# A change to a kernel

A Trainium2 kernel in raw Bass. Each change is traced through the code before it is run; then its result is given, and at the end why.

## The inputs

From the reference program:

~~~python
kernel_name = 'mk_xattn_ffn_d2_seqx_r8_6fc798'
~~~

The reference program's inputs, by name, type and shape:

~~~text
x: float32 [4, 512, 128]
ctx_1024: float32 [4, 77, 128]
mask_Bx1xSxS2_fk0: float32 [4, 1, 512, 77]
L0_xattn_Wq: float32 [128, 128]
L0_xattn_bq: float32 [128]
L0_xattn_Wk: float32 [128, 128]
L0_xattn_bk: float32 [128]
L0_xattn_Wv: float32 [128, 128]
L0_xattn_bv: float32 [128]
L0_xattn_Wo: float32 [128, 128]
L0_xattn_bo: float32 [128]
L0_ffn_wqkv: float32 [2, 128, 1536]
L0_ffn_q_scale: float32 [2, 64]
L0_ffn_k_scale: float32 [2, 64]
L0_ffn_wo: float32 [2, 512, 128]
L0_ffn_ln_g: float32 [2, 128]
L0_ffn_ln_b: float32 [2, 128]
L0_ffn_w1: float32 [2, 128, 682]
L0_ffn_b1: float32 [2, 682]
L0_ffn_w2: float32 [2, 341, 128]
L0_ffn_b2: float32 [2, 128]
L1_xattn_Wq: float32 [128, 128]
L1_xattn_bq: float32 [128]
L1_xattn_Wk: float32 [128, 128]
L1_xattn_bk: float32 [128]
L1_xattn_Wv: float32 [128, 128]
L1_xattn_bv: float32 [128]
L1_xattn_Wo: float32 [128, 128]
L1_xattn_bo: float32 [128]
L1_ffn_ln1_w: float32 [128]
L1_ffn_ln1_b: float32 [128]
L1_ffn_ln2_w: float32 [128]
L1_ffn_ln2_b: float32 [128]
L1_ffn_Wqkv: float32 [128, 384]
L1_ffn_bqkv: float32 [384]
L1_ffn_Wo: float32 [128, 128]
L1_ffn_bo: float32 [128]
L1_ffn_gate_W: float32 [128, 8]
L1_ffn_fc1_w: float32 [8, 512, 128]
L1_ffn_fc1_b: float32 [8, 512]
L1_ffn_fc2_w: float32 [8, 128, 512]
L1_ffn_fc2_b: float32 [8, 128]
~~~

## The kernel

This version passes the check below. Parts that the changes do not touch are left out, as marked.

~~~python
from contextlib import ExitStack
import concourse.bass as bass
from concourse import mybir
from concourse.alu_op_type import AluOpType as ALU
F32 = mybir.dt.float32
ACT = mybir.ActivationFunctionType
X_AXIS = mybir.AxisListType.X
P = 128
BATCH, SEQ, CTX = 4, 512, 77
STREAMS = 2
TURN, USE = 2, 3
TILES = SEQ // P
HEADS, HD = 16, 8
LAYERS, LHEADS, LHD, WIN = 2, 8, 64, 64
PAIRS = LHEADS // 2
VN = 96
VW = (LHEADS - 1) * (LHD + 1) + VN + 1
HID = 341
EXPERTS, FFN = 8, 512
FC = FFN // P
EXPERT_SLOTS = 4
TOPK = 6
HALF = SEQ // 2
SCALE = float(HD) ** -0.5
QK_SCALE = 8.0
EPS = 1e-5
NEG = -1e15
SENTINEL = -3.0e38
REPLACED = -3.3e38
WEIGHTS = (
    [("aq", P), ("ak", P), ("av", P), ("ao", 4 * P), ("abq", 1), ("abk", 1), ("abv", P), ("abo", P)]
    + [(f"{n}{l}", LHD) for l in range(LAYERS) for n in ("qs", "ks")]
# ... lines 33 to 38 left out
CONSTS = [("ident", P), ("nident", P), ("headmask", HEADS), ("ind", HEADS), ("nind", HEADS), ("local", 2 * P),
          ("causal", SEQ), ("rot", TILES * 2 * 2 * LHD), ("dft", TILES * SEQ), ("idft", TILES * SEQ)]
def columns(parts):
    at, out = 0, {}
    for name, n in parts:
        out[name] = (at, at + n)
        at += n
    return out, at
WCOL, WTOTAL = columns(WEIGHTS)
CCOL, CTOTAL = columns(CONSTS)
STAY = WCOL["qkv0"][0]
LAYER_COLS = WCOL["qkv1"][0] - STAY
PLACES = [max(LAYER_COLS, 2 * TILES * SEQ, EXPERT_SLOTS * 2 * FFN), max(LAYER_COLS, WTOTAL - WCOL["ln1w"][0])]
CAUSAL_UNITS = [(t, list(range(h, h + n))) for t, n in enumerate((4, 2, 1, 1)) for h in range(0, HEADS, n)]
LAST_UNIT = [max(u for u, (t, _) in enumerate(CAUSAL_UNITS) if t == tile) for tile in range(TILES)]
class Ring:
    def __init__(self, sem, name, banks):
        self.banks = banks
        self.full = [sem(f"{name}_full{i}") for i in range(len(banks))]
        self.free = [sem(f"{name}_free{i}") for i in range(len(banks))]
        self.at = {}
    def reused(self):
        s, n = len(self.at) % len(self.banks), len(self.at) // len(self.banks)
        return (self.free[s], n) if n else None
    def take(self, key):
        assert key not in self.at, key
        i = len(self.at)
        self.at[key] = (i % len(self.banks), i // len(self.banks))
        return self.bank(key)
    def bank(self, key):
        return self.banks[self.at[key][0]]
    def filled(self, key):
        s, n = self.at[key]
        return self.full[s], n + 1
    def emptied(self, key):
        s, n = self.at[key]
        return self.free[s], n + 1
    def fill(self, key):
        return self.full[self.at[key][0]]
    def empty(self, key):
        return self.free[self.at[key][0]]
class Marks:
    def __init__(self, sem, name, keys):
        self.sem = sem(name)
        self.n = {k: i + 1 for i, k in enumerate(keys)}
    def done(self, key):
        return self.sem, self.n[key]
NA, ND = 4 * TILES, len(CAUSAL_UNITS)
class Stream:
    def __init__(self, index, sem, sb, psum):
# ... lines 89 to 93 left out
        self.maskb = sb("maskb" + s, [P, TILES, CTX])
        normal = sb("normal" + s, [P, 2, 512])
        self.ntok = normal[:, 0, :].rearrange("p (t d) -> p t d", t=TILES)
        self.nT = normal[:, 1, :]
        self.hT = sb("hT" + s, [P, SEQ])
        self.QT = sb("QT" + s, [P, SEQ])
        self.probs = sb("probs" + s, [P, 2, 512])
        self.probsT = sb("probsT" + s, [P, 2, 512])
        region = sb("region" + s, [P, REGION])
        def part(at, *shape, rows=P):
            n = 1
            for d in shape:
                n *= d
            assert at + n <= REGION
            flat = region[0:rows, at:at + n]
            if len(shape) == 1:
                return flat
            if len(shape) == 2:
                return flat.rearrange("p (a b) -> p a b", a=shape[0])
            return flat.rearrange("p (a b c) -> p a b c", a=shape[0], b=shape[1])
        self.kTmA = part(0, HEADS, CTX)
        self.kA = part(1280, CTX)
        self.vA = part(1408, HEADS, 32)
        self.kTmD = part(0, HEADS, SEQ)
        self.vD = part(HEADS * SEQ, TILES, HEADS, 32)
        self.kD = self.nT_free = normal[:, 0, :]
        self.recip = normal[:, 0, :]
        self.oP = self.hT[:].rearrange("p (j q) -> p j q", j=4)
        kz, qz, vz = LHEADS * (WIN + SEQ), PAIRS * SEQ, TILES * VW
        self.kTz = part(0, LHEADS, WIN + SEQ)
        self.qT = part(kz, PAIRS, SEQ)
        self.oT = self.qT
        self.hidB = part(kz, 3, SEQ)
        self.vnat = part(kz + qz, TILES, VW)
        self.vmix = part(kz + qz + vz, TILES, VW)
        n = LHEADS * (LHD + 1)
        self.vnat_heads = self.vnat[:, :, 0:n].rearrange("p t (h d) -> p t h d", h=LHEADS)
        self.vmix_heads = self.vmix[:, :, 0:n].rearrange("p t (h d) -> p t h d", h=LHEADS)
        self.sq = self.probsT[:]
        self.t1 = [self.probs[:], sb("turned_qk" + s, [P, 2, 512])[:]]
        self.t2 = normal[:]
        self.o8 = normal[:, 0, :]
        self.gl = self.probs[:]
        self.p1, self.p2, self.wf, self.wx, self.of = (part(512 * i, 512) for i in range(5))
        self.kvtok = part(2560, 2 * P)
        self.ktok, self.vtok = part(2560, P), part(2560 + P, P)
        self.corr = sb("corr" + s, [HEADS, SEQ + 2])
        self.rep = sb("rep" + s, [HEADS, SEQ + 2])
        self.ew = sb("ew" + s, [HEADS, SEQ])
        self.G = sb("G" + s, [P, 4, HEADS])
        self.top = sb("top" + s, [HEADS, 24])
        self.hid = region[:, 0:2 * FC * SEQ].rearrange("p (a c n) -> p a c n", a=2, c=FC)
        self.logit = sb("logit" + s, [P, TILES, 16])
        self.lrep = sb("lrep" + s, [P, TILES, 16])
        self.gtop = sb("gtop" + s, [P, TILES, 8])
        self.gtwo = sb("gtwo" + s, [P, TILES, 8])
        self.gex = sb("gex" + s, [P, TILES, 8])
        self.gsum = sb("gsum" + s, [P, TILES])
        self.gates = sb("gates" + s, [P, TILES, 8])
        self.gT = self.QT[0:EXPERTS, :]
        self.stats = sb("stats" + s, [P, TILES, 6])
# ... lines 155 to 159 left out
        self.mx = sb("mx" + s, [P, 2, 4])
        self.nm = sb("nm" + s, [P, 2, 4])
        self.rden = sb("rden" + s, [P, 2, 4])
        self.S = Ring(sem, "scores" + s, [psum(f"psS{s}_{i}")[:] for i in range(2)])
        self.T = Ring(sem, "turned" + s, [psum("psT" + s)[:]])
        self.M = Ring(sem, "products" + s, [psum("psM" + s)[:]])
        LT = [(l, t) for l in range(LAYERS) for t in range(TILES)]
        LNS = ["A", "B", ("F", 0), ("F", 1), "C", "D0", "D1", "D2"]
        UNITS = [("A", u) for u in range(NA)] + [("B", l, u) for l in range(LAYERS) for u in range(2 * TILES)] \
            + [("D", u) for u in range(ND)]
        def marks(name, keys):
            return Marks(sem, name + s, keys)
        self.stats_ready = marks("stats_ready", LNS)
        self.rstd_ready = marks("rstd_ready", LNS)
        self.normed = marks("normed", LNS)
        self.maxima = marks("maxima", UNITS)
        self.centered = marks("centered", [("A", u) for u in range(NA)])
        self.exps = marks("exps", UNITS)
        AD = [(k, t) for k in "AD" for t in range(TILES)]
        self.reciprocals = marks("reciprocals", AD)
        self.prepared = marks("prepared", ["A kv", "D k"])
        self.masked_keys = marks("masked_keys", ["D"])
        self.cleared = marks("cleared", ["B", "D"])
        self.ones = marks("ones", ["B"])
        self.squares = marks("squares", [(l, t, j) for l, t in LT for j in range(2)])
        self.sums = marks("sums", LT)
        self.norms = marks("norms", LT)
        self.turns_added = marks("turns_added", LT)
        self.rotated = marks("rotated", LT)
        self.biased = marks("biased", ["A", ("B", 0), ("B", 1), "C", "D"])
        self.ffn_added = marks("ffn_added", ["B"])
        self.spectra = marks("spectra", ["C qk", "C vw"])
        self.peak = marks("peak", ["C", "D"])
        self.selection_exps = marks("selection_exps", ["C", "D"])
        self.selection = marks("selection", ["C", "D"])
        self.finished = marks("finished", ["D"])
        self.mask_scaled = marks("mask_scaled", ["A"])
        self.x_in = sem("x_in" + s)
        self.ctx_in = sem("ctx_in" + s)
        self.mask_in = sem("mask_in" + s)
        self.x_out = sem("x_out" + s)
REGION = LHEADS * (WIN + SEQ) + PAIRS * SEQ + 2 * TILES * VW
steps_seen = {}
def program(nc, x_dram, ctxT_dram, mask_dram, weights_dram, experts_dram, consts_dram, out_dram, last_stage="D"):
    with ExitStack() as stack:
        sems = []
        def sem(name):
            s = stack.enter_context(nc.semaphore(name))
            sems.append(s)
            return s
        def sb(name, shape):
            return stack.enter_context(nc.sbuf_tensor(name, shape, F32))
        def psum(name):
            return stack.enter_context(nc.psum_tensor(name, [P, 512], F32))
# ... lines 214 to 217 left out
        def w(name, rows=P):
            a, b = WCOL[name]
            for first, buffer in ((WCOL["ln1w"][0], place[1]), (WCOL["qkv1"][0], place[1]), (STAY, place[0]), (0, wt)):
                if a >= first:
                    return buffer[0:rows, a - first:b - first]
        def c(name, rows=P):
            a, b = CCOL[name]
            return cs[0:rows, a:b]
        ident = c("ident")
        dft, idft = (place[0][:, i * TILES * SEQ:(i + 1) * TILES * SEQ].rearrange("p (t f) -> p t f", t=TILES) for i in range(2))
        experts = place[0][:, 0:EXPERT_SLOTS * 2 * FFN].rearrange("p (s n) -> p s n", s=EXPERT_SLOTS)
        rot_base = c("rot").rearrange("p (t q a d) -> p t q a d", t=TILES, q=2, a=2)
        rot = [sb("rot", [P, TILES, 2, 2, LHD])[:], rot_base]
        streams = [Stream(i, sem, sb, psum) for i in range(STREAMS)]
        dve_chain = sem("dve_chain")
        pool_chain = sem("pool_chain")
        expert_in = [sem(f"expert_in{i}") for i in range(EXPERT_SLOTS)]
        layer_in = [sem(f"layer_in{l}") for l in range(LAYERS)]
        fourier_in = sem("fourier_in")
        causal_in = sem("causal_in")
        batch_sems = list(sems)
        weights_in = sem("weights_in")
        consts_in = sem("consts_in")
        set_up = sem("set_up")
        def alternate(engine, stream_program):
            lanes = [stream_program(st) for st in streams]
            names = [[] for _ in streams]
            while any(lane is not None for lane in lanes):
                for i in range(STREAMS):
                    if lanes[i] is None:
                        continue
                    try:
                        names[i].append(next(lanes[i]))
                    except StopIteration:
                        lanes[i] = None
            assert steps_seen.setdefault("steps", names[0]) == names[0] == names[1], engine
        with nc.Block() as block:
            @block.sync
            def _(sp):
                sp.dma_start(cs[:], consts_dram[:, 0:CCOL["dft"][0]]).then_inc(consts_in, 16)
                sp.dma_start(wt[:], weights_dram[:, 0:STAY]).then_inc(weights_in, 16)
            @block.vector
            def _(dve):
                v = nc.vector
                v.memset(mhalf[:], -0.5)
                for st in streams:
                    v.memset(st.kTz.rearrange("p a b -> p (a b)")[:, 0:1], 0.0)
                    v.memset(st.vnat.rearrange("p a b -> p (a b)"), 0.0)
                    v.memset(st.vmix.rearrange("p a b -> p (a b)"), 0.0)
                    v.memset(st.probsT[:], 0.0)
                    v.memset(st.small[:], 0.0)
                    v.memset(st.corr[:, SEQ:SEQ + 2], SENTINEL)
                    v.memset(st.top[:, 8 + TOPK:16], SENTINEL)
                    v.memset(st.logit[:, :, 8:16], SENTINEL)
                    v.memset(st.gtwo[:, :, 2:8], SENTINEL)
            @block.gpsimd
            def _(pool):
# ... lines 275 to 277 left out
                for l in range(LAYERS):
                    for j, name in enumerate(("qs", "ks")):
                        s = w(f"{name}{l}")
                        g.tensor_tensor(rot[l][:, :, j, 0, :], rot_base[:, :, j, 0, :],
                                        s[:, None, :].broadcast_to([P, TILES, LHD]), ALU.mult)
                        for o, i in ((0, 32), (32, 0)):
                            last = g.tensor_tensor(rot[l][:, :, j, 1, o:o + 32], rot_base[:, :, j, 1, o:o + 32],
                                                   s[:, None, i:i + 32].broadcast_to([P, TILES, 32]), ALU.mult)
                    last.then_inc(set_up, 1)
                    pool.wait_ge(set_up, l + 1)
        with nc.Fori(0, BATCH // STREAMS) as round_no:
            with nc.Block() as block:
                @block.tensor
                def _(pe):
                    def reuse(ring):
                        before = ring.reused()
                        if before:
                            pe.wait_ge(*before)
                    def turn(st, key, source, rows=P, cols=P, n=TILES, at=P):
                        reuse(st.T)
                        bank = st.T.take(key)
                        for i in range(n):
                            last = nc.tensor.transpose(bank[0:cols, i * at:i * at + rows], source(i), ident[0:rows, 0:rows])
                        last.then_inc(st.T.fill(key), 1)
                    def product(st, key, terms, rows=P, cols=SEQ, ring=None):
                        ring = ring or st.M
                        reuse(ring)
                        bank = ring.take(key)
                        for i, (lhsT, rhs) in enumerate(terms):
                            last = nc.tensor.matmul(bank[0:rows, 0:cols], lhsT, rhs, start=(i == 0), stop=(i == len(terms) - 1))
                        last.then_inc(ring.fill(key), 1)
                    def tokens(st, key, terms, cols=P):
                        reuse(st.M)
                        bank = st.M.take(key)
                        for t in range(TILES):
                            pairs = terms(t)
                            for i, (lhsT, rhs) in enumerate(pairs):
                                last = nc.tensor.matmul(bank[:, t * cols:(t + 1) * cols], lhsT, rhs,
                                                        start=(i == 0), stop=(i == len(pairs) - 1))
                        last.then_inc(st.M.fill(key), 1)
                    def tile(buf, t):
                        return buf[:, t * P:(t + 1) * P]
                    def stream_program(st):
# ... lines 321 to 334 left out
                        pe.wait_ge(*M.emptied("A q"))
                        pe.wait_ge(*st.prepared.done("A kv"))
                        wo = w("ao").rearrange("p (j d) -> p j d", j=4)
                        for i in range(NA + 4):
                            if TURN <= i < NA + TURN:
                                u = i - TURN
                                pe.wait_ge(*st.exps.done(("A", u)))
                                turn(st, ("A p", u), lambda n: st.probs[:, u % 2, n * CTX:(n + 1) * CTX], cols=CTX)
                            if i < NA:
                                t, g = divmod(i, 4)
                                product(st, ("A s", i), [(tile(st.QT, t), st.kTmA[:, 4 * g:4 * g + 4, :].rearrange("p h k -> p (h k)"))],
                                        cols=4 * CTX, ring=S)
                            if USE <= i < NA + USE:
# ... lines 348 to 356 left out
                                if g == 3:
                                    last.then_inc(M.fill(("A o", t)), 1)
                            if i >= 4 + USE and i % 4 == USE % 4:
                                t = (i - 4 - USE) // 4
                                pe.wait_ge(*M.emptied(("A o", t)))
# ... lines 362 to 469 left out
                        def spectrum(key, plus, minus, cols):
                            reuse(M)
                            bank = M.take(key)
                            for i in range(4):
                                f = (i % 2) * P
                                p, second = (st.p1, plus) if i < 2 else (st.p2, minus)
                                for n, rhs in enumerate((plus, second)):
                                    last = nc.tensor.matmul(bank[:, i * cols:(i + 1) * cols], p[:, n * HALF + f:n * HALF + f + P],
                                                            rhs, start=(n == 0), stop=(n == 1))
                            last.then_inc(M.fill(key), 1)
                        pe.wait_ge(*st.spectra.done("C qk"))
                        spectrum("C g", c("ind"), c("nind"), HEADS)
                        yield "C g"
                        pe.wait_ge(*M.emptied("C g"))
                        product(st, "C corr", [(st.G[:, i, :], idft[:, i, :]) for i in range(4)], rows=HEADS)
                        yield "C corr"
                        product(st, "C vf", [(st.vtok, dft[:, 0, :])])
                        yield "C vf"
                        pe.wait_ge(*st.selection.done("C"))
                        turn(st, "C w", lambda t: st.ew[:, t * P:(t + 1) * P], rows=HEADS, at=HEADS)
                        yield "C w"
                        pe.wait_ge(*T.emptied("C w"))
# ... lines 492 to 497 left out
                        product(st, "C out", [(tile(st.of, i), idft[:, i, :]) for i in range(4)])
                        yield "C out"
                        pe.wait_ge(*M.emptied("C out"))
                        tokens(st, "C wo", lambda t: [(tile(nT, t), w("co"))])
                        yield "C wo"
                        if last_stage == "C":
                            return
                        pe.wait_ge(causal_in, 16)
                        pe.wait_ge(*st.normed.done("D1"))
                        turn(st, "D n", lambda t: ntok[:, t])
                        yield "D n"
                        pe.wait_ge(*T.emptied("D n"))
                        product(st, "D k", [(w("dqkv")[:, P:2 * P], nT[:])])
                        yield "D k"
                        product(st, "D q", [(w("dqkv")[:, 0:P], nT[:])])
                        yield "D q"
                        tokens(st, "D v", lambda t: [(tile(nT, t), w("dqkv")[:, 2 * P:3 * P])])
                        yield "D v"
                        pe.wait_ge(*M.emptied("D q"))
                        pe.wait_ge(*M.emptied("D v"))
                        pe.wait_ge(*st.prepared.done("D k"))
                        pe.wait_ge(*st.masked_keys.done("D"))
                        wo = w("dwo").rearrange("p (j d) -> p j d", j=4)
                        for i in range(ND + 4):
                            if TURN <= i < ND + TURN:
                                u = i - TURN
                                t, heads = CAUSAL_UNITS[u]
                                pe.wait_ge(*st.exps.done(("D", u)))
                                turn(st, ("D p", u), lambda n: st.probs[:, u % 2, n * P:(n + 1) * P], n=len(heads) * (t + 1))
                            if i < ND:
                                t, heads = CAUSAL_UNITS[i]
                                wide = (t + 1) * P
                                reuse(S)
                                bank = S.take(("D s", i))
                                for n, h in enumerate(heads):
                                    last = nc.tensor.matmul(bank[:, n * wide:(n + 1) * wide], tile(st.QT, t), st.kTmD[:, h, 0:wide],
                                                            start=True, stop=True)
                                last.then_inc(S.fill(("D s", i)), 1)
                            if USE <= i < ND + USE:
                                u = i - USE
                                t, heads = CAUSAL_UNITS[u]
                                if u == 0 or CAUSAL_UNITS[u - 1][0] != t:
                                    reuse(M)
                                    bank_o = M.take(("D o", t))
                                pe.wait_ge(*T.emptied(("D p", u)))
                                for k in range(t + 1):
                                    for n, h in enumerate(heads):
                                        at = (n * (t + 1) + k) * P
                                        r, j = 32 * (h % 4), h // 4
                                        last = nc.tensor.matmul(bank_o[r:r + 32, j * P:(j + 1) * P], st.vD[:, k, h, :],
                                                                st.probsT[:, u % 2, at:at + P], start=(k == 0), stop=(k == t),
                                                                skip_group_check=True)
                                if LAST_UNIT[t] == u:
                                    last.then_inc(M.fill(("D o", t)), 1)
                            if i - USE - 1 in LAST_UNIT:
                                t = LAST_UNIT.index(i - USE - 1)
                                pe.wait_ge(*M.emptied(("D o", t)))
                                product(st, ("D wo", t), [(st.oP[:, j, :], wo[:, j, :]) for j in range(4)], cols=P, ring=T)
# ... lines 556 to 562 left out
                        def up(e):
                            pe.wait_ge(expert_in[e % EXPERT_SLOTS], 16 * (e // EXPERT_SLOTS + 1))
                            for n in range(FC):
                                product(st, ("D f1", e, n), [(experts[:, e % EXPERT_SLOTS, n * P:(n + 1) * P], nT[:])], ring=S)
# ... lines 567 to 585 left out
                def _(act):
                    def stream_program(st):
                        S, T, M, x, y, ntok, nT, hT = st.S, st.T, st.M, st.x, st.y, st.ntok, st.nT, st.hT
                        def turned(key):
                            act.wait_ge(*T.filled(key))
                            return T.bank(key)
                        def shift(key):
                            src = turned(key)
                            nc.scalar.activation(hT[0:64, :], src[0:64, :], ACT.Copy)
                            nc.scalar.activation(hT[64:P, 1:SEQ], src[64:P, 0:SEQ - 1], ACT.Copy).then_inc(T.empty(key), 1)
                        def turned_out(key, u, rows=P, n=512):
                            src = turned(key)
                            nc.scalar.activation(st.probsT[0:rows, u % 2, 0:n], src[0:rows, 0:n], ACT.Copy
                                                 ).then_inc(T.empty(key), 1)
# ... lines 600 to 602 left out
                        for i in range(NA + 4):
                            if TURN <= i < NA + TURN:
                                turned_out(("A p", i - TURN), i - TURN, rows=CTX)
                            if i < NA:
                                act.wait_ge(*st.centered.done(("A", i)))
                                row = st.probs[:, i % 2, 0:4 * CTX]
                                nc.scalar.activation(row, row, ACT.Exp).then_inc(st.exps.sem, 1)
                            yield ("A", i)
                        if last_stage == "A":
                            return
                        for l in range(LAYERS):
# ... lines 614 to 616 left out
                            for i in range(TILES + 1):
                                if i < TILES:
                                    for j, name in enumerate(("B q", "B k")):
                                        key = (name, l, i)
                                        act.wait_ge(*S.filled(key))
                                        if i and j == 0:
                                            act.wait_ge(*st.sums.done((l, i - 1)))
                                        nc.scalar.activation(st.sq[:, j, :], S.bank(key), ACT.Square).then_inc(st.squares.sem, 1)
# ... lines 625 to 677 left out
                        def copied(key, dst):
                            act.wait_ge(*M.filled(key))
                            nc.scalar.activation(dst, M.bank(key), ACT.Copy).then_inc(M.empty(key), 1)
# ... lines 681 to 710 left out
                        act.wait_ge(*M.filled("D k"))
                        nc.scalar.activation(st.kD, M.bank("D k"), ACT.Identity, bias=w("dbk")).then_inc(M.empty("D k"), 1)
                        yield "D q"
                        act.wait_ge(*M.filled("D q"))
# ... lines 715 to 736 left out
                        def hidden(e):
                            for n in range(FC):
                                key = ("D f1", e, n)
                                act.wait_ge(*S.filled(key))
                                nc.scalar.activation(st.hid[:, e % 2, n, :], S.bank(key), ACT.Gelu, bias=fc1b[:, e, n:n + 1]
                                                     ).then_inc(S.empty(key), 1)
# ... lines 743 to 755 left out
                def _(dve):
                    v = nc.vector
                    chained = [0]
                    def link(instruction):
                        chained[0] += 1
                        instruction.then_inc(dve_chain, 1)
                        dve.wait_ge(dve_chain, chained[0])
                    def stream_program(st):
                        S, T, M, x, y, ntok, nT, hT = st.S, st.T, st.M, st.x, st.y, st.ntok, st.nT, st.hT
                        probs, mx, nm = st.probs, st.mx, st.nm
                        def layer_norm(key, source, out):
                            for t in range(TILES):
                                last = v.bn_stats(st.stats[:, t], source(t))
                            link(last)
                            for t in range(TILES):
                                last = v.bn_aggr(st.mv[:, t], st.stats[:, t])
                            last.then_inc(st.stats_ready.sem, 1)
                            dve.wait_ge(*st.rstd_ready.done(key))
                            for t in range(TILES):
                                last = v.tensor_scalar(out[:, t], source(t), st.mv[:, t, 0:1], st.rstd[:, t:t + 1],
                                                       ALU.subtract, ALU.mult)
                            last.then_inc(st.normed.sem, 1)
                        def made(key, ring=None):
                            ring = ring or M
                            dve.wait_ge(*ring.filled(key))
                            return ring.bank(key)
                        def add_tokens(key, stream):
                            src = made(key).rearrange("p (t d) -> p t d", t=TILES)
                            v.tensor_tensor(stream[:], src, stream[:], ALU.add).then_inc(M.empty(key), 1)
                        def denominators(stage, t):
                            link(v.stream_shuffle(st.recip, made((stage + " o", t)), [HD] * 32))
                            v.reciprocal(st.recip, st.recip).then_inc(st.reciprocals.sem, 1)
                        def normalize(stage, t):
                            dve.wait_ge(*st.reciprocals.done((stage, t)))
                            if t:
                                dve.wait_ge(*T.filled((stage + " wo", t - 1)))
                            v.tensor_tensor(st.oP.rearrange("p j q -> p (j q)"), M.bank((stage + " o", t)), st.recip, ALU.mult
                                            ).then_inc(M.empty((stage + " o", t)), 1)
                        def add_tile(key, stream, t):
                            src = made(key, T)
                            v.tensor_tensor(stream[:, t], src[:, 0:P], stream[:, t], ALU.add).then_inc(T.empty(key), 1)
# ... lines 797 to 810 left out
                        dve.wait_ge(*M.emptied("A kv"))
                        v.tensor_copy(st.small[:, 5:6], st.small[:, 4:5]).then_inc(st.prepared.sem, 1)
                        yield "A q"
                        v.tensor_scalar(st.QT[:], made("A q"), w("abq"), SCALE, ALU.add, ALU.mult).then_inc(M.empty("A q"), 1)
                        dve.wait_ge(*st.mask_scaled.done("A"))
                        for i in range(NA + 4):
# ... lines 817 to 846 left out
                        for l in range(LAYERS):
# ... lines 848 to 871 left out
                            for i in range(2 * TILES + 4):
                                if i < 2 * TILES:
# ... lines 874 to 879 left out
                                    for n in range(4):
                                        last = v.tensor_tensor_reduce(
                                            probs[:, k, n * P:(n + 1) * P], S.bank(key)[:, n * P:(n + 1) * P], mask,
                                            1.0, SENTINEL, ALU.add, ALU.max, mx[:, k, n:n + 1])
                                    last.then_inc(S.empty(key), 1)
                                    dve.wait_ge(*S.emptied(key))
                                    v.tensor_scalar(nm[:, k, :], mx[:, k, :], -QK_SCALE, None, ALU.mult).then_inc(st.maxima.sem, 1)
                                if USE <= i < 2 * TILES + USE:
                                    u = i - USE
                                    t, half = divmod(u, 2)
                                    if half == 0 and t:
                                        dve.wait_ge(*T.filled(("B o", l, t - 1)))
                                    key = ("B o", l, u)
                                    src = made(key)[:, 0:4 * VN].rearrange("p (h d) -> p h d", h=4)
                                    link(v.reciprocal(st.rden[:, half, 0:4], src[:, :, LHD]))
                                    v.tensor_tensor(st.o8.rearrange("p (a h d) -> p a h d", a=2, h=4)[:, half],
                                                    src[:, :, 0:LHD], st.rden[:, half, 0:4, None].broadcast_to([P, 4, LHD]),
                                                    ALU.mult).then_inc(M.empty(key), 1)
                                yield ("B s", l, i)
                            yield ("B wo", l)
# ... lines 900 to 908 left out
                            for i in range(3):
# ... lines 910 to 912 left out
                                v.scalar_tensor_tensor(out=st.hidB[:, i, :], in0=S.bank(key), scalar=w(f"b1a{l}")[:, i:i + 1],
                                                       in1=st.gl[:, i % 2, :], op0=ALU.add, op1=ALU.mult).then_inc(S.empty(key), 1)
                                yield ("B w1", l, i)
                            dve.wait_ge(*st.biased.done(("B", l)))
# ... lines 917 to 930 left out
                        v.tensor_tensor(hT[:].rearrange("p (t d) -> p t d", t=TILES), made("C q").rearrange("p (t d) -> p t d", t=TILES),
                                        w("cbq")[:, None, :].broadcast_to([P, TILES, P]), ALU.add).then_inc(M.empty("C q"), 1)
                        yield "C qf"
                        def multiply_spectra(first, second, cd_first):
                            dve.wait_ge(*M.emptied(second))
                            psum, sbuf = made(first), st.wf
                            v.tensor_tensor(st.p1, psum, sbuf, ALU.mult)
                            ab, cd = (sbuf, psum) if cd_first else (psum, sbuf)
                            v.tensor_tensor(st.p2[:, 0:HALF], ab[:, HALF:], cd[:, 0:HALF], ALU.mult)
                            v.tensor_tensor(st.p2[:, HALF:], ab[:, 0:HALF], cd[:, HALF:], ALU.mult).then_inc(M.empty(first), 1)
                            dve.wait_ge(*M.emptied(first))
                            v.memset(st.p2[:, HALF:HALF + 1], 0.0)
                            link(v.tensor_copy(st.p2[:, 0:1], st.p1[:, HALF:HALF + 1]))
                            v.memset(st.p1[:, HALF:HALF + 1], 0.0).then_inc(st.spectra.sem, 1)
                        multiply_spectra("C qf", "C kf", False)
                        yield "C g"
                        v.tensor_copy(st.G[:], made("C g")[:, 0:4 * HEADS].rearrange("p (i h) -> p i h", i=4)
                                      ).then_inc(M.empty("C g"), 1)
                        yield "C corr"
                        top, rep, ew, corr = st.top, st.rep, st.ew, st.corr
                        v.tensor_copy(corr[:, 0:SEQ], made("C corr")[0:HEADS, :]).then_inc(M.empty("C corr"), 1)
                        dve.wait_ge(*M.emptied("C corr"))
                        link(v.max(top[:, 0:8], corr[:, 0:SEQ]))
                        v.tensor_scalar(top[:, 16:17], top[:, 0:1], -1.0, None, ALU.mult).then_inc(st.peak.sem, 1)
                        link(v.tensor_copy(top[:, 8:8 + TOPK], top[:, 0:TOPK]))
                        link(v.match_replace(rep[:], top[:, 8:16], corr[:], REPLACED))
                        link(v.tensor_tensor(rep[:, 0:SEQ], rep[:, 0:SEQ], corr[:, 0:SEQ], ALU.not_equal))
                        dve.wait_ge(*st.selection_exps.done("C"))
                        link(v.tensor_tensor(ew[:], ew[:], rep[:, 0:SEQ], ALU.mult))
                        link(v.tensor_reduce(top[:, 17:18], ew[:], X_AXIS, ALU.add))
                        link(v.reciprocal(top[:, 18:19], top[:, 17:18]))
                        v.tensor_scalar(ew[:], ew[:], top[:, 18:19], None, ALU.mult).then_inc(st.selection.sem, 1)
                        yield "C vf"
                        yield "C w"
                        yield "C wf"
                        multiply_spectra("C wf", "C vf", True)
                        yield "C of"
                        yield "C out"
                        yield "C wo"
                        dve.wait_ge(*st.biased.done("C"))
                        add_tokens("C wo", x)
                        if last_stage == "C":
                            return
                        dve.wait_ge(*M.emptied("C wo"))
                        layer_norm("D0", lambda t: x[:, t], y)
                        dve.wait_ge(*st.normed.done("D0"))
                        layer_norm("D1", lambda t: y[:, t], ntok)
                        yield "D n"
                        yield "D k"
                        dve.wait_ge(*M.emptied("D k"))
                        for h in range(HEADS // 2):
                            last = v.tensor_scalar(st.kTmD[:, h, :], st.kD, c("headmask")[:, h:h + 1], None, ALU.mult)
                        last.then_inc(st.prepared.sem, 1)
                        yield "D q"
                        yield "D v"
                        dve.wait_ge(*st.cleared.done("D"))
                        v.memset(st.vD[:, :, :, HD:HD + 1], 1.0)
                        v.tensor_tensor(st.vD[:, :, :, 0:HD], made("D v").rearrange("p (t h d) -> p t h d", t=TILES, h=HEADS),
                                        w("dbv").rearrange("p (h d) -> p h d", h=HEADS)[:, None, :, :].broadcast_to([P, TILES, HEADS, HD]),
                                        ALU.add).then_inc(M.empty("D v"), 1)
                        for i in range(ND + 4):
                            if i - USE - 1 in LAST_UNIT:
                                normalize("D", LAST_UNIT.index(i - USE - 1))
                            if i < ND:
                                t, heads = CAUSAL_UNITS[i]
                                wide = (t + 1) * P
                                key = ("D s", i)
                                k = i % 2
                                if i >= 2:
                                    dve.wait_ge(*T.filled(("D p", i - 2)))
                                dve.wait_ge(*S.filled(key))
                                mask = c("causal")[:, SEQ - wide:SEQ]
                                for n in range(len(heads)):
                                    last = v.tensor_tensor_reduce(
                                        probs[:, k, n * wide:(n + 1) * wide], S.bank(key)[:, n * wide:(n + 1) * wide], mask,
                                        1.0, SENTINEL, ALU.add, ALU.max, mx[:, k, n:n + 1])
                                last.then_inc(S.empty(key), 1)
                                dve.wait_ge(*S.emptied(key))
                                n = len(heads)
                                v.tensor_scalar(nm[:, k, 0:n], mx[:, k, 0:n], -SCALE, None, ALU.mult).then_inc(st.maxima.sem, 1)
                            if i - USE in LAST_UNIT:
                                denominators("D", LAST_UNIT.index(i - USE))
                            if i - USE - 1 in LAST_UNIT:
                                t = LAST_UNIT.index(i - USE - 1)
                                if t == 0:
                                    dve.wait_ge(*st.biased.done("D"))
# ... lines 1017 to 1028 left out
                        link(last)
                        v.tensor_tensor(gex[:], logit[:, :, 0:8], gtop[:, :, 0:1].broadcast_to([P, TILES, 8]), ALU.subtract
                                        ).then_inc(st.peak.sem, 1)
                        link(v.tensor_copy(gtwo[:, :, 0:2], gtop[:, :, 0:2]))
# ... lines 1033 to 1036 left out
                        dve.wait_ge(*st.selection_exps.done("D"))
                        link(v.tensor_tensor(gex[:], gex[:], lrep[:, :, 0:8], ALU.mult))
                        link(v.tensor_reduce(st.gsum[:], gex[:], X_AXIS, ALU.add))
                        link(v.reciprocal(st.gsum[:], st.gsum[:]))
                        v.tensor_tensor(st.gates[:], gex[:], st.gsum[:, :, None].broadcast_to([P, TILES, 8]), ALU.mult
                                        ).then_inc(st.selection.sem, 1)
                        yield "D up"
# ... lines 1044 to 1048 left out
                        for e in range(EXPERTS):
# ... lines 1050 to 1053 left out
                            for t in range(TILES):
                                last = v.scalar_tensor_tensor(out=y[:, t], in0=src[:, t * P:(t + 1) * P], scalar=st.gates[:, t, e:e + 1],
                                                              in1=y[:, t], op0=ALU.mult, op1=ALU.add)
                            last.then_inc(M.empty(key), 1)
                            yield ("D e", e)
# ... lines 1059 to 1062 left out
                def _(pool):
                    g = nc.gpsimd
                    chained = [0]
                    def link(instruction):
                        chained[0] += 1
                        instruction.then_inc(pool_chain, 1)
                        pool.wait_ge(pool_chain, chained[0])
                    def stream_program(st):
                        S, T, M, x, y = st.S, st.T, st.M, st.x, st.y
                        def rsqrt(key):
                            pool.wait_ge(*st.stats_ready.done(key))
                            link(g.tensor_scalar(st.small[:, 0:TILES], st.mv[:, :, 1], EPS, None, ALU.add))
                            g.tensor_tensor(st.rstd[:], st.small[:, 0:TILES], mhalf[:, 0:TILES], ALU.pow).then_inc(st.rstd_ready.sem, 1)
                        def add_bias(stream, name):
                            g.tensor_tensor(stream[:], stream[:], w(name)[:, None, :].broadcast_to([P, TILES, P]), ALU.add
                                            ).then_inc(st.biased.sem, 1)
                        pool.wait_ge(set_up, LAYERS)
                        pool.wait_ge(st.mask_in, 16)
                        rsqrt("A")
                        yield "A n"
                        g.tensor_scalar(st.maskb[:], st.maskb[:], NEG, None, ALU.mult).then_inc(st.mask_scaled.sem, 1)
                        pool.wait_ge(*st.normed.done("A"))
                        add_bias(x, "abo")
                        yield "A q"
                        for i in range(NA + 4):
                            if i < NA:
                                k = i % 2
                                pool.wait_ge(*st.maxima.done(("A", i)))
                                s = st.probs[:, k, 0:4 * CTX].rearrange("p (h k) -> p h k", h=4)
                                g.tensor_tensor(s, s, st.mx[:, k, :, None].broadcast_to([P, 4, CTX]), ALU.subtract
                                                ).then_inc(st.centered.sem, 1)
                            yield ("A", i)
# ... lines 1095 to 1099 left out
                        for l in range(LAYERS):
                            yield ("B y", l)
                            for i in range(TILES + 1):
                                if i < TILES:
# ... lines 1104 to 1106 left out
                                    for name in ("B q", "B k"):
                                        pool.wait_ge(*S.emptied((name, l, i)))
                                    g.tensor_tensor(st.t1[i % 2], st.t1[i % 2], st.t2, ALU.add).then_inc(st.turns_added.sem, 1)
                                yield ("B qk", l, i)
                            for i in range(2 * TILES + 4):
# ... lines 1112 to 1122 left out
                        pool.wait_ge(*M.emptied(("B w2", LAYERS - 1)))
                        g.tensor_tensor(x[:], x[:], y[:], ALU.add).then_inc(st.ffn_added.sem, 1)
                        if last_stage == "B":
                            return
                        yield "C kv"
                        rsqrt("C")
                        pool.wait_ge(*st.normed.done("C"))
                        add_bias(x, "cbo")
                        g.memset(st.vD[:], 0.0).then_inc(st.cleared.sem, 1)
                        for name in ("kf", "n", "q", "qf", "g", "corr", "vf", "w", "wf", "of", "out", "wo"):
                            yield "C " + name
                        if last_stage == "C":
                            return
                        rsqrt("D0")
                        rsqrt("D1")
                        pool.wait_ge(*st.normed.done("D1"))
                        pool.wait_ge(causal_in, 16)
                        add_bias(y, "dbo")
                        yield "D n"
                        yield "D k"
                        pool.wait_ge(*M.emptied("D k"))
                        for h in range(HEADS // 2, HEADS):
                            last = g.tensor_scalar(st.kTmD[:, h, :], st.kD, c("headmask")[:, h:h + 1], None, ALU.mult)
                        last.then_inc(st.masked_keys.sem, 1)
                        yield "D q"
                        yield "D v"
                        for i in range(ND + 4):
                            yield ("D", i)
                        rsqrt("D2")
                        for name in ("n2", "gate", "up", "g", "b2"):
                            yield "D " + name
                        for e in range(EXPERTS):
                            yield ("D e", e)
                    alternate("pool", stream_program)
                @block.sync
                def _(sp):
                    def batches(dram, st):
                        return dram.rearrange("(r s) n d -> s r n d", s=STREAMS)[st.index]
                    for st in streams:
                        here = bass.ds(round_no, 1)
                        sp.dma_start(st.x[:], batches(x_dram, st)[here, :, :].rearrange("o (t p) d -> p (o t) d", p=P)).then_inc(st.x_in, 16)
                        sp.dma_start(st.ctxT[:], batches(ctxT_dram, st)[here, :, :].rearrange("o p k -> p (o k)")).then_inc(st.ctx_in, 16)
                        sp.dma_start(st.maskb[:], batches(mask_dram, st)[here, :, :].rearrange("o (t p) k -> p (o t) k", p=P)).then_inc(st.mask_in, 16)
                    for l in range(LAYERS):
                        a = STAY + l * LAYER_COLS
# ... lines 1168 to 1204 left out
def constants():
    import numpy as np
    out = np.zeros((P, CTOTAL), np.float32)
    def put(name, value):
        a, b = CCOL[name]
        out[:, a:b] = np.asarray(value).reshape(P, b - a)
    part = np.arange(P)
    put("ident", np.eye(P))
    put("nident", -np.eye(P))
    put("headmask", part[:, None] // HD == np.arange(HEADS)[None, :])
    ind = (part[:, None] // HD == np.arange(HEADS)[None, :]) / HD
    put("ind", ind)
    put("nind", -ind)
# ... lines 1218 to 1226 left out
    freqs = np.tile(pos[:, None] * inv[None, :], (1, 2)).astype(np.float32)
    base = (half + 0.4 * LHD) / (1.4 * LHD)
    scale = np.tile(base[None, :] ** ((pos - SEQ // 2) / (WIN // 2))[:, None], (1, 2)).astype(np.float64)
# ... lines 1230 to 1244 left out
def pack_weights(a):
    import numpy as np
    out = np.zeros((P, WTOTAL), np.float32)
    def put(name, value, rows=P):
        lo, hi = WCOL[name]
        out[:rows, lo:hi] = np.asarray(value).reshape(rows, hi - lo)
    def row(v):
        return np.broadcast_to(np.asarray(v)[None, :], (P, len(v)))
    def spread(v):
        wide = np.zeros((4, 32, 4, P), np.float32)
        wide[:, :HD] = np.asarray(v).reshape(4, 4, HD, P).transpose(1, 2, 0, 3)
        return wide
# ... lines 1257 to 1299 left out
def pack_experts(fc1_w, fc2_w):
    import numpy as np
    fc1 = np.asarray(fc1_w).transpose(0, 2, 1)
    fc2 = np.asarray(fc2_w).reshape(EXPERTS, P, FC, P).transpose(0, 3, 2, 1).reshape(EXPERTS, P, FFN)
    return np.ascontiguousarray(np.concatenate([fc1, fc2], 2))
def kernel(**inputs):
# ... lines 1306 to 1317 left out
    args = [nc.dram_tensor(n, v.shape, F32, kind="ExternalInput").ap() for n, v in arrays.items()]
    args.append(nc.dram_tensor("x_result", (BATCH, SEQ, P), F32, kind="ExternalOutput").ap())
# ... lines 1320 to 1323 left out
~~~

## The check

Each version is built for the chip and then run in the instruction-level simulator with its race detector on. The run must end, and the outputs must be finite and agree with the reference within bounds. A version can fail by a data race, a semaphore race, a deadlock, NaN or inf, wrong values, a read of memory that it has not written, or a refusal by the build. The simulator fills memory that was never written with NaN and refuses most reads of bytes that still belong to an earlier tile.

## Change 1, to the kernel above

~~~diff
--- before.py
+++ after.py
@@ -8,6 +8,7 @@
 P = 128
 BATCH, SEQ, CTX = 4, 512, 77
 STREAMS = 2
+LAG = 1
 TURN, USE = 2, 3
 TILES = SEQ // P
 HEADS, HD = 16, 8
@@ -116,8 +117,9 @@
         self.vA = part(1408, HEADS, 32)
         self.kTmD = part(0, HEADS, SEQ)
         self.vD = part(HEADS * SEQ, TILES, HEADS, 32)
-        self.kD = self.nT_free = normal[:, 0, :]
-        self.recip = normal[:, 0, :]
+        self.kD = normal[:, 0, :]
+        turned_qk = sb("turned_qk" + s, [P, 2, 512])
+        self.recip = turned_qk[:, 0, :]
         self.oP = self.hT[:].rearrange("p (j q) -> p j q", j=4)
         kz, qz, vz = LHEADS * (WIN + SEQ), PAIRS * SEQ, TILES * VW
         self.kTz = part(0, LHEADS, WIN + SEQ)
@@ -130,7 +132,7 @@
         self.vnat_heads = self.vnat[:, :, 0:n].rearrange("p t (h d) -> p t h d", h=LHEADS)
         self.vmix_heads = self.vmix[:, :, 0:n].rearrange("p t (h d) -> p t h d", h=LHEADS)
         self.sq = self.probsT[:]
-        self.t1 = [self.probs[:], sb("turned_qk" + s, [P, 2, 512])[:]]
+        self.t1 = [self.probs[:], turned_qk[:]]
         self.t2 = normal[:]
         self.o8 = normal[:, 0, :]
         self.gl = self.probs[:]
@@ -178,7 +180,7 @@
         AD = [(k, t) for k in "AD" for t in range(TILES)]
         self.reciprocals = marks("reciprocals", AD)
         self.prepared = marks("prepared", ["A kv", "D k"])
-        self.masked_keys = marks("masked_keys", ["D"])
+        self.masked_keys = marks("masked_keys", range(1, TILES))
         self.cleared = marks("cleared", ["B", "D"])
         self.ones = marks("ones", ["B"])
         self.squares = marks("squares", [(l, t, j) for l, t in LT for j in range(2)])
@@ -239,17 +241,22 @@
         weights_in = sem("weights_in")
         consts_in = sem("consts_in")
         set_up = sem("set_up")
+        def mask_keys(engine, st, t):
+            return engine.tensor_tensor(st.kTmD[:, :, t * P:(t + 1) * P], st.kD[:, None, t * P:(t + 1) * P].broadcast_to([P, HEADS, P]),
+                                        c("headmask")[:, :, None].broadcast_to([P, HEADS, P]), ALU.mult)
         def alternate(engine, stream_program):
             lanes = [stream_program(st) for st in streams]
             names = [[] for _ in streams]
+            at = 0
             while any(lane is not None for lane in lanes):
                 for i in range(STREAMS):
-                    if lanes[i] is None:
+                    if lanes[i] is None or at < i * LAG:
                         continue
                     try:
                         names[i].append(next(lanes[i]))
                     except StopIteration:
                         lanes[i] = None
+                at += 1
             assert steps_seen.setdefault("steps", names[0]) == names[0] == names[1], engine
         with nc.Block() as block:
             @block.sync
@@ -516,7 +523,6 @@
                         pe.wait_ge(*M.emptied("D q"))
                         pe.wait_ge(*M.emptied("D v"))
                         pe.wait_ge(*st.prepared.done("D k"))
-                        pe.wait_ge(*st.masked_keys.done("D"))
                         wo = w("dwo").rearrange("p (j d) -> p j d", j=4)
                         for i in range(ND + 4):
                             if TURN <= i < ND + TURN:
@@ -527,6 +533,8 @@
                             if i < ND:
                                 t, heads = CAUSAL_UNITS[i]
                                 wide = (t + 1) * P
+                                if t and i - 1 in LAST_UNIT:
+                                    pe.wait_ge(*st.masked_keys.done(t))
                                 reuse(S)
                                 bank = S.take(("D s", i))
                                 for n, h in enumerate(heads):
@@ -978,9 +986,7 @@
                         yield "D n"
                         yield "D k"
                         dve.wait_ge(*M.emptied("D k"))
-                        for h in range(HEADS // 2):
-                            last = v.tensor_scalar(st.kTmD[:, h, :], st.kD, c("headmask")[:, h:h + 1], None, ALU.mult)
-                        last.then_inc(st.prepared.sem, 1)
+                        mask_keys(v, st, 0).then_inc(st.prepared.sem, 1)
                         yield "D q"
                         yield "D v"
                         dve.wait_ge(*st.cleared.done("D"))
@@ -1141,9 +1147,8 @@
                         yield "D n"
                         yield "D k"
                         pool.wait_ge(*M.emptied("D k"))
-                        for h in range(HEADS // 2, HEADS):
-                            last = g.tensor_scalar(st.kTmD[:, h, :], st.kD, c("headmask")[:, h:h + 1], None, ALU.mult)
-                        last.then_inc(st.masked_keys.sem, 1)
+                        for t in range(1, TILES):
+                            mask_keys(g, st, t).then_inc(st.masked_keys.sem, 1)
                         yield "D q"
                         yield "D v"
                         for i in range(ND + 4):
~~~

### Trace

1. Hunks in order.
   - `LAG = 1` is a new constant.
   - `recip` moves from `normal[:, 0, :]` to `turned_qk[:, 0, :]`. `kD` stays, the alias `nT_free` goes, and `turned_qk` is allocated earlier with the same shape; `t1[1]` names it.
   - `masked_keys` goes from one key to keys 1, 2, 3.
   - `mask_keys` is a new helper: one `tensor_tensor` over all 16 heads for one tile of 128 columns.
   - `alternate` delays stream 1 by `i * LAG` turns.
   - PE loses its wait on `masked_keys.done("D")` before the D loop and gains `masked_keys.done(t)` inside it.
   - DVE masks tile 0. Pool masks tiles 1 to 3 with one increment each.

2. Shapes of the helper. `kTmD` is [128, 16, 512], so the output slice is [128, 16, 128] with head step 512. `kD[:, None, ...]` broadcasts to the same shape with a zero head step, and headmask [128, 16] broadcasts along the last dim. All three are fp32 in SBUF starting at partition 0, so the Pool form touches no PSUM and the DVE form has both inputs in one quadrant. `c` is defined above the helper, and both engines read headmask before the change. The values equal the old ones: column k of head h is `kD[k] * headmask[h]`. Legal and equal.

3. Does every PE read of `kTmD` follow its write? `CAUSAL_UNITS` has 4, 8, 16 and 16 units, ND = 44 and `LAST_UNIT` = [3, 11, 27, 43]. At i = 0, t = 0, wide = 128: tile 0 only, covered by `prepared.done("D k")`, value 2 (value 1 was "A kv"). At i = 4, t = 1, i-1 = 3 is a last unit: wait for 1, columns 0:256. At i = 12: wait for 2, columns 0:384. At i = 28: wait for 3, columns 0:512. Units between follow on PE's queue. Only Pool increments this semaphore, and in tile order, so a value of 2 means tiles 1 and 2 are written. Pool is eight cores, but its completion covers all of them, as the Trainium skill's GPSIMD page states, and the semaphore rides on the instruction itself. Consecutive Pool instructions here write disjoint columns and read nothing Pool wrote. Closed by `pe.wait_ge(*st.masked_keys.done(t))`.

4. Can Pool now overlap an old `kD` with something newer? Pool may still read `kD` while PE and DVE run tile 0 units. The former `recip` in `normal[:, 0, :]` would have overwritten it at i = 6, when `denominators("D", 0)` runs. The move to `turned_qk` removes that. The other aliases of that half are `ntok`, `o8` and `t2`. `o8` and `t2` belong to B. `ntok` is next a normalization target under "D2", whose call is left out, after the D loop. Before that, DVE waits `S.filled(("D s", 28))`, which PE raises after its wait for 3; so all Pool reads are over. Closed by that chain.

5. Is `turned_qk` free when `recip` uses it? `t1[1]` is used in B for odd i; the lines writing it are partly left out, and Pool adds into it with `turns_added`. In A, recip is written by `stream_shuffle`, linked, inverted and read by `normalize`, all on DVE. The last read raises `M.empty(("A o", 3))`, PE waits for that before its "A wo" product, and all of B descends from it. In D, B's uses lie behind PE's B and C products. Between tiles, `denominators` for t+1 waits `M.filled(("D o", t+1))`; the one-bank ring M makes PE wait for the emptying by `normalize(t)`, so the old recip is read first. The shuffle writes all 512 columns before the reciprocal reads them. No stale read or unwritten byte.

6. Does the new split reach bytes that C still reads? Pool formerly wrote heads 8 to 15, columns 4096 up. It now also writes in 128:4096, over `p1` to `of` (0:2560) and `kvtok` (2560:2816). The last printed readers are PE's "C vf" (`vtok`) and "C out" (`of`). Pool waits `M.emptied("D k")`, ACT's increment after `M.filled("D k")`, which PE raises after "C out" and "C wo"; matmuls complete in program order. DVE's reads of `wf` precede `M.empty("C wf")`, which PE needs to reuse M. DVE's new heads 8 to 15 reach 4096:8192, B's buffers, behind the same wait. `vD` begins at 8192, so Pool's clearing is clear of it.

7. DVE and Pool write `kTmD` at once, and PE reads tile 0 while Pool writes tile 2. The bytes are disjoint: 128h-wide blocks at offset 0 against 128, 256 and 384 in each 512. No shared byte, hence no race, provided the detector compares the bytes accessed. In the later D experts, ACT overwrites columns 0:4096 as `hid`; those writes follow PE's f1 products, after all masks and score matmuls.

8. The lag: turn at = 0 runs stream 0's step 0 only; at = 1 runs stream 0 step 1, then stream 1 step 0; the tail runs stream 1 alone. The loop ends when both lanes are None, and both lists still hold the same names. Each engine takes the same order. Could an engine's step k wait for another's step k+1? In D, PE waits `normed("D1")` in the step where DVE makes it, "D p" u = i-2 waits exps from an earlier step, and Pool's masks sit in the "D q" step, before the loop. `selection("C")` is made in the step before its wait. Rings and PSUM banks are per stream, so the lag swaps no owner.

9. Shared loads: stream 0 is one step ahead. Experts have 4 slots, so a slot would need the other stream to be several experts behind before the load of e+4 blocked stream 0 forever; one step is less. Causal weights follow B and are waited for after C, many steps apart. The DMA waits are left out, so their exact conditions are not visible. `dve_chain` and `pool_chain` count in emission order, which `link` still follows.

10. `masked_keys` reaches 3 rather than 1 per round. It is created through the same `sem`, before `batch_sems = list(sems)`, hence in the batch list; the clearing is left out, but a list of semaphores does not depend on their counts. PE waits for all three values, so no increment is pending at the round's end.

11. Weighing: no fault follows from the printed lines. The riskiest new access is Pool's late read of `kD` and write of tiles 1 to 3 beside PE's scores; it closes with `masked_keys.done(t)` and the moved `recip`. Residual doubt lies in left-out DMA waits under the lag and a possible hidden use of `nT_free`. The forecast is a pass.

Verdict before the run: it passes the check (chance of passing: 83 in 100).

### Result

The version passed the check.

## Why change 1 passed

A near version failed with a data race:

~~~text
RaceCondition: Single-core race (core 0)
WRITE(normal_1) without proper synchronization with prior op READ(normal_1) which is Pool instruction #149, but this WRITE is only synchronized with Pool instructions through #148.
Prior Instruction I-7505 :  PL TensorTensor out=[dt.float32@region_1_set+256:[[11072, 128], [512, 16], [1, 128]]] in=[dt.float32@normal_1_set+256:[[1024, 128], [0, 16], [1, 128]], dt.float32@cs_set+256:[[2096, 128], [1, 16], [0, 128]]] op=AluOpType.mult  update:S[masked_keys_1]++1
[cut]
~~~

From that version to this one:

~~~diff
--- before.py
+++ after.py
@@ -9,5 +9,5 @@
 BATCH, SEQ, CTX = 4, 512, 77
 STREAMS = 2
-LAG = 2
+LAG = 1
 TURN, USE = 2, 3
 TILES = SEQ // P
@@ -118,6 +118,7 @@
         self.kTmD = part(0, HEADS, SEQ)
         self.vD = part(HEADS * SEQ, TILES, HEADS, 32)
-        self.kD = self.nT_free = normal[:, 0, :]
-        self.recip = normal[:, 0, :]
+        self.kD = normal[:, 0, :]
+        turned_qk = sb("turned_qk" + s, [P, 2, 512])
+        self.recip = turned_qk[:, 0, :]
         self.oP = self.hT[:].rearrange("p (j q) -> p j q", j=4)
         kz, qz, vz = LHEADS * (WIN + SEQ), PAIRS * SEQ, TILES * VW
@@ -132,5 +133,5 @@
         self.vmix_heads = self.vmix[:, :, 0:n].rearrange("p t (h d) -> p t h d", h=LHEADS)
         self.sq = self.probsT[:]
-        self.t1 = [self.probs[:], sb("turned_qk" + s, [P, 2, 512])[:]]
+        self.t1 = [self.probs[:], turned_qk[:]]
         self.t2 = normal[:]
         self.o8 = normal[:, 0, :]
~~~

The weak place is the lifetime of `kD`. Pool now masks tiles 1 to 3 while the D loop already runs, so `normal[:, 0, :]` must stay intact until Pool's last read. The line that keeps it is `self.recip = turned_qk[:, 0, :]`.

The near version had `self.recip = normal[:, 0, :]`, the same bytes as `kD`. Its message gives the prior READ as a Pool TensorTensor on `normal_1` at +256, writing `region_1` at +256: the mask of tile 2, instruction #149. The unnamed WRITE is likely the `stream_shuffle` of `denominators("D", 0)` at i = 6. Before it DVE waits for `S.filled(("D s", 6))`, which PE raises after `masked_keys` reaches 1. That covers the mask of tile 1, which fits "only synchronized with Pool instructions through #148". `LAG` differs between the two versions as well, but it only reorders the steps of the streams and gives this write no wait for stream 1's mask of tile 2.

In the kernel before the change both buffers also shared these bytes, but PE's `pe.wait_ge(*st.masked_keys.done("D"))` before the loop put every Pool read of `kD` before the first shuffle of the D loop.

The deciding rule comes from code and message: a buffer that one engine reads may be rewritten by another engine only after a wait that covers its last reader.

The trace in hindsight. Step 4 decided it: it asked whether Pool's late `kD` reads meet the old `recip`, placed the first shuffle at i = 6, and found the move. The near run confirms that hazard.

Step 7 is false in "128h-wide blocks": each block is 128 columns wide and starts at 512h plus 0, 128, 256 or 384. Its finding of disjoint bytes stands.

Step 4's D2 call, step 5's B uses of `turned_qk`, step 8's D exps, step 9's load waits and step 10's clearing rested on left-out lines. The pass settles the doubts about the lag and `nT_free` for the simulator; the chip is not run.

To carry over. When a wait for all of a producer's work is split into per-tile waits inside a loop, check each buffer that the late tiles still read for aliases written in the loop, and compare the count waited for before that write with the last reader's count.
